# A change to a kernel

A Trainium2 kernel in raw Bass. Each change is traced through the code before it is run; then its result is given, and at the end why.

## The inputs

From the reference program:

~~~python
kernel_name = 'mk_early_fusion_d1_tok_img512_r4_073b1d'
~~~

The reference program's inputs, by name, type and shape:

~~~text
x: float32 [16, 3, 176, 208]
txt: float32 [16, 128, 128]
L0_tok_W: float32 [128, 768]
L0_tok_b: float32 [128]
L0_tok_cls_token: float32 [1, 1, 128]
L0_tok_pos_emb: float32 [1, 144, 1]
L0_attn_in_w: float32 [512, 128]
L0_attn_in_b: float32 [512]
L0_attn_conv_w: float32 [256, 1, 4]
L0_attn_conv_b: float32 [256]
L0_attn_xp_w: float32 [288, 256]
L0_attn_xp_b: float32 [288]
L0_attn_dt_w: float32 [256, 256]
L0_attn_dt_b: float32 [256]
L0_attn_A_log: float32 [256, 16]
L0_attn_D_skip: float32 [256]
L0_attn_out_w: float32 [128, 256]
L0_attn_out_b: float32 [128]
L0_attn_ln_g: float32 [128]
L0_attn_ln_b: float32 [128]
L0_ffn_Wr: float32 [128, 8]
L0_ffn_W1: float32 [8, 128, 512]
L0_ffn_b1: float32 [8, 512]
L0_ffn_W2: float32 [8, 512, 128]
L0_ffn_b2: float32 [8, 128]
~~~

## The kernel

This version passes the check below. Parts that the changes do not touch are left out, as marked.

~~~python
from contextlib import ExitStack
import concourse.bass as bass
from concourse import mybir
ALU = mybir.AluOpType
ACT = mybir.ActivationFunctionType
AX = mybir.AxisListType
F32 = mybir.dt.float32
BF16 = mybir.dt.bfloat16
I32 = mybir.dt.int32
P = 128
B = 16
NPATCH = 143
# ... lines 13 to 16 left out
NS = 16
KC = 4
E = 8
FT = 4
# ... lines 21 to 38 left out
REST = T - HEAD
SEG = REST + 1
QUAD = 4
# ... lines 42 to 45 left out
def each_batch(eng, body):
    body(0, 0, True)
    body(1, 1, True)
    with eng.Fori(1, B // 2) as i:
        for s in range(2):
            body(i * 2 + s, s, False)
def pipelined(eng, *steps):
    lag = max(g for _, g in steps)
    start = lag + 2 + lag % 2
    def turn(i):
        for body, g in steps:
            if 0 <= i - g < B:
                body(i - g, (i - g) % 2)
    for i in range(start):
        turn(i)
    with eng.Fori(start // 2, B // 2) as k:
        for p in range(2):
            for body, g in steps:
                body(k * 2 + (p - g), (p - g) % 2)
    for i in range(B, B + lag):
        turn(i)
def freed(eng, sem, b, back, per=1):
    if not isinstance(b, int):
        eng.wait_ge(sem, b * per + (1 - back) * per)
    elif b >= back:
        eng.wait_ge(sem, min(b + 1 - back, B) * per)
def nothing(*_):
    pass
def build_program(nc, patches, txt, tokw, tok_rows, tok_cols, vecs, inw, convw, xpw, xprow, xpb, dtw, alog, outw, wr,
# ... lines 75 to 78 left out
    bc_tab = [nc.dram_tensor(f"bc_tab{g}", [NS, 2, QUAD, REST], F32, kind="Internal").ap() for g in range(B // QUAD)]
    dt_tab = [nc.dram_tensor(f"dt_tab{g}", [P * NH, 2, QUAD, REST], F32, kind="Internal").ap()
              for g in range(B // QUAD)]
    carry_tab = nc.dram_tensor("carry_tab", [P * PAIRS, CARRY], F32, kind="Internal").ap()
    with ExitStack() as ctx:
        def sb(name, shape, dt=F32):
            return ctx.enter_context(nc.sbuf_tensor(name, shape, dt))
        def sem(name):
            return ctx.enter_context(nc.semaphore(name))
# ... lines 88 to 91 left out
        work = sb("work", [P, WORK])
# ... lines 93 to 131 left out
        class Scratch:
            def __init__(self, off=B * T):
                self.off = off
            def take(self, *shape, **kw):
                size = 1
                for d in shape:
                    size *= d
                v = view(work, self.off, *shape, **kw)
                self.off += size if kw.get("dtype") != BF16 else size // 2
                assert self.off <= WORK, self.off
                return v
            def two(self, *shape, **kw):
                return [self.take(*shape, **kw) for _ in range(2)]
# ... lines 145 to 148 left out
        stage_done = [sem(f"stage{k}_done") for k in range(3)]
# ... lines 150 to 152 left out
        passed = sem("passed")
        def apart(eng):
            eng.sem_inc(passed, 1)
        block = ctx.enter_context(nc.Block())
        class Norm:
            def __init__(self, name, src, dst, src_ok, m):
                self.src, self.dst, self.src_ok, self.turn = src, dst, src_ok, (self, 1)
                self.mean, self.cent, self.sq, self.var, self.log, self.rstd, self.out = (
                    sem(f"{name}_{n}") for n in ("mean", "cent", "sq", "var", "log", "rstd", "out"))
                self.sqb, self.logb, self.rsb = m.two(T), m.two(T), m.two(T)
            def pe_mean(self, b, s):
# ... lines 164 to 166 left out
                pe.matmul(bank[5][:, 0:T], meanm[:, :], row(self.src, b), start=True, stop=True).then_inc(self.mean, 1)
# ... lines 168 to 177 left out
            def act_rstd(self, b, s):
                act = nc.scalar
                act.wait_ge(self.var, b + 1)
                act.activation(self.logb[s], bank[6][:, 0:T], ACT.Ln, bias=vec[:, V_EPS:V_EPS + 1]).then_inc(
# ... lines 182 to 185 left out
            def dve_center(self, b, s):
                dve = nc.vector
                dve.wait_ge(self.mean, b + 1)
                dve.tensor_tensor(row(self.dst, b), row(self.src, b), bank[5][:, 0:T], ALU.subtract).then_inc(
# ... lines 190 to 194 left out
        (consts_in, late_in, tok_mm, tok_ev, in_mm, in_ev, conv_tap, conv_ok, c_exp, c_log, c_sig, x_ok, pads_ok,
         nvec_ok, negA_exp, negA_ok, h_saved) = (
            sem(n) for n in ("consts_in", "late_in", "tok_mm", "tok_ev", "in_mm", "in_ev", "conv_tap", "conv_ok",
                             "c_exp", "c_log", "c_sig", "x_ok", "pads_ok", "nvec_ok", "negA_exp", "negA_ok",
                             "h_saved"))
        batch_in = [sem(f"batch_in{s}") for s in range(2)]
# ... lines 201 to 204 left out
        tokr_s = m.take(P, rows=3)
        tokc_s = m.take(TI, rows=3)
# ... lines 207 to 214 left out
        (w_mm, w_ev, bias_ok, xp_mm, bcf_ev, dt_mm, dt_abs, dt_exp, dt_log, dt_relu, dt_ser, dt_mask, dt_sel, dt_ok,
         dtx_ok, xph_ok, y_ok) = (sem(n) for n in (
             "w_mm", "w_ev", "bias_ok", "xp_mm", "bcf_ev", "dt_mm", "dt_abs", "dt_exp", "dt_log", "dt_relu",
             "dt_ser", "dt_mask", "dt_sel", "dt_ok", "dtx_ok", "xph_ok", "y_ok"))
        bc_kept = [sem(f"bc_kept{s}") for s in range(2)]
        dt_kept = sem("dt_kept")
        drel = m.two(NH, T)
        dser, dmask = m.take(NH, T), m.take(NH, T, dtype=I32)
        bcf = [view(work, WORK - (2 - i) * T, T, rows=32) for i in range(2)]
        def steps_pe(pe):
# ... lines 225 to 238 left out
            def rows(b, s):
                freed(pe, bcf_ev, b, 1)
                apart(pe)
# ... lines 242 to 256 left out
        def steps_act(act):
# ... lines 258 to 267 left out
            def sp_a(b, s):
                act.wait_ge(dt_mm, b + 1)
                apart(act)
                for h in range(NH):
                    a = nc.scalar.activation(both(dt, b)[:, h, :], bank[(4, 7)[h]][:, 0:T], ACT.Abs,
                                             bias=dt_bias[:, h:h + 1])
                a.then_inc(dt_abs, 1)
            def sp_e(b, s):
                act.wait_ge(dt_abs, b + 1)
                apart(act)
                nc.scalar.activation(both(dt, b), both(dt, b), ACT.Exp, scale=-1.0).then_inc(dt_exp, 1)
            def sp_l(b, s):
                act.wait_ge(dt_exp, b + 1)
                freed(act, dt_ok, b, 2)
                apart(act)
                nc.scalar.activation(dlog[s], both(dt, b), ACT.Ln, bias=1.0).then_inc(dt_log, 1)
            def rows(b, s):
                act.wait_ge(xp_mm, b + 1)
                if not (isinstance(b, int) and b < 2):
                    act.wait_ge(bc_kept[s], b * 24 - s * 24)
                nc.scalar.activation(bcf[s], bank[1][0:32, 0:T], ACT.Identity, bias=xph[:, :],
# ... lines 289 to 295 left out
        def steps_dve(dve):
# ... lines 297 to 321 left out
            def series_end(b, s):
# ... lines 323 to 329 left out
                apart(dve)
                nc.vector.copy_predicated(dlog[s], dmask, dser).then_inc(dt_sel, 1)
            def total(b, s):
                dve.wait_ge(dt_sel, b + 1)
                dve.wait_ge(dt_relu, NH * b + NH)
                apart(dve)
                nc.vector.tensor_tensor(both(dt, b), dlog[s], drel[s], ALU.add).then_inc(dt_ok, 1)
            def times_x(b, s):
                dve.wait_ge(dt_ok, b + 1)
                apart(dve)
                nc.vector.tensor_tensor(both(dtx, b), both(dt, b), both(xs, b), ALU.mult).then_inc(dtx_ok, 1)
            return setup, relu, series, series_end, total, times_x
        def start_sync(sp):
# ... lines 343 to 348 left out
            def keep_rows(b):
                s, g, j = b % 2, b // QUAD, b % QUAD
                sp.wait_ge(bcf_ev, b + 1)
                sp.dma_start(bc_head[:, b, :], bcf[s][:, 0:HEAD]).then_inc(bc_kept[s], 16)
                for a in range(2):
                    sp.dma_start(bc_tab[g][:, a, j, :], bcf[s][a * NS:(a + 1) * NS, HEAD:T]).then_inc(bc_kept[s], 16)
            def keep_dt(b):
                g, j = b // QUAD, b % QUAD
# ... lines 357 to 389 left out
        def start_act(act):
            for dst, src in EARLY:
                act.dma_start(dst, src).then_inc(consts_in, 16)
# ... lines 393 to 398 left out
            def pad(b, s):
                act.wait_ge(in_mm, b + 1)
                freed(act, conv_ok, b, 2)
                for h in range(NH):
                    a = nc.scalar.activation(xpad[s][:, h, KC - 1:], bank[2 + h][:, 0:T], ACT.Identity,
                                             bias=vec[:, V_INB + h:V_INB + h + 1])
                a.then_inc(in_ev, 1)
            def c_e(b, s):
                act.wait_ge(conv_ok, b + 1)
                apart(act)
                nc.scalar.activation(both(dtx, b), both(xs, b), ACT.Exp, scale=-1.0).then_inc(c_exp, 1)
            def c_l(b, s):
                act.wait_ge(c_exp, b + 1)
                apart(act)
                nc.scalar.activation(both(dtx, b), both(dtx, b), ACT.Ln, bias=1.0).then_inc(c_log, 1)
            def c_s(b, s):
                act.wait_ge(c_log, b + 1)
                apart(act)
                nc.scalar.activation(both(dtx, b), both(dtx, b), ACT.Exp, scale=-1.0).then_inc(c_sig, 1)
            setup, sp_a, sp_e, sp_l, rows, skip = steps_act(act)
            pipelined(act, (c_e, 5), (norm_in.act_square, 1), (c_l, 5), (evict, 0), (c_s, 5), (pad, 3),
                      (norm_in.act_rstd, 1), (setup, 6), (sp_a, 6), (rows, 6), (sp_e, 6), (sp_l, 6),
                      (skip, 9))
        def start_dve(dve):
            for s in range(2):
                nc.vector.memset(xpad[s][:, :, 0:KC - 1], 0.0).then_inc(pads_ok, 1)
            dve.wait_ge(consts_in, 16 * len(EARLY))
            nc.vector.tensor_scalar(nvec[:, :], vec[:, V_INB:V_INB + 2 * NH], -1.0, None, ALU.mult).then_inc(nvec_ok, 1)
            dve.wait_ge(pads_ok, 2)
            def conv(b, s):
                dve.wait_ge(in_ev, b + 1)
                for k in range(KC):
                    for h in range(NH):
                        tap = convw_s[:, h * KC + k:h * KC + k + 1]
                        x_k, to = xpad[s][:, h, k:k + T], both(xs, b)[:, h, :]
                        if k == 0:
                            a = nc.vector.tensor_scalar(to, x_k, tap, vec[:, V_CB + h:V_CB + h + 1], ALU.mult,
                                                        ALU.add)
                        else:
                            dve.wait_ge(conv_tap, b * 7 + (NH * k + h - 1))
                            a = nc.vector.scalar_tensor_tensor(to, x_k, tap, to, ALU.mult, ALU.add)
                        a.then_inc(conv_ok if k == KC - 1 and h == NH - 1 else conv_tap, 1)
            def silu(b, s):
                dve.wait_ge(c_sig, b + 1)
                apart(dve)
                nc.vector.tensor_tensor(both(xs, b), both(xs, b), both(dtx, b), ALU.mult).then_inc(x_ok, 1)
            setup, relu, series, series_end, total, times_x = steps_dve(dve)
            pipelined(dve, (relu, 7), (norm_in.dve_scale, 3), (series, 7), (norm_in.dve_center, 1),
                      (series_end, 7), (conv, 4), (total, 7), (silu, 5), (times_x, 7), (setup, 6))
        def start_pool(pool):
            for dst, src in LATE:
                pool.dma_start(dst, src).then_inc(late_in, 16)
        m = Scratch(0)
        s_rowB, s_rowC = m.two(PAIRS // 2 * B * HEAD)
        s_mask = m.take(QUAD * SEG)
# ... lines 454 to 459 stand in the diff
        at += PAIRS * CARRY
        s_max, s_live, s_ones, s_cnt = (view(first, at + i * PAIRS, PAIRS) for i in range(4))
        at += 4 * PAIRS
        s_tab = view(first, at, PAIRS + 3)
        at += PAIRS + 3
        s_below = view(first, at, P)
        at += P
        s_mine = view(first, at, CARRY)
        at += CARRY
        s_col = view(first, at, 16)
        s_idx = view(first, at + 16, 4, dtype=I32)
        s_jI = view(first, at + 20, 4, dtype=I32)
        at += 24
        live = view(first, at, PAIRS, rows=1, dtype=I32)
        at += PAIRS
        assert at <= 2 * KT * TI + KT * P + 2 * NH * T
# ... lines 476 to 482 stand in the diff
        packed = [sem(f"scan_packed{g}") for g in range(B // QUAD)]
        (s_set, s_masked, s_apad, s_flag, s_flagged, s_base, s_list, s_listed, s_tabbed, s_mine_in, s_skip) = (
            sem(n) for n in ("scan_set", "scan_mask", "scan_apad", "scan_flag", "scan_flagged", "scan_base", "scan_list",
                             "scan_listed", "scan_tabbed", "scan_mine", "scan_skip"))
        ROWS = [(0, 1), (1, 2), (2, 4), (4, 8), (8, 16)]
        K_FIRST, K_LOOP = NS, NS + B // 2 + B // QUAD
        REGION = [0, 1, 2, 0]
        LIST_HOT, LIST_ALL = 5, 16
        def until(eng, name, value):
            if not isinstance(value, int) or value > 0:
                eng.wait_ge(S[name], value)
        class Head:
            def __init__(self, n):
                self.k = self.n = n
                self.w, self.L = n % 4, n % 2
                self.clips, self.used = 2 * n + 2, n + 1
            def flat(self, buf):
                return buf[:, 0:B * NH * HEAD]
            body = flat
            def decays(self, buf):
                return self.flat(buf).rearrange("p (s t) -> p s t", t=HEAD)[:, :, 1:]
            def half(self, buf, q):
                n = B * NH * HEAD // 2
                return buf[:, q * n:(q + 1) * n]
            def log_half(self, buf, h):
                return self.flat(buf).rearrange("p (b h t) -> p b h t", h=NH, t=HEAD)[:, :, h, :]
            def both(self, arr):
                return arr[:, :, :, 0:HEAD]
            def tokens(self, arr, q):
                return arr[:, q * (B // 2):(q + 1) * (B // 2), :, 0:HEAD]
            def row(self, rows):
                return rows[:, self.n * B * HEAD:(self.n + 1) * B * HEAD].rearrange(
                    "p (b o t) -> p b o t", b=B, o=1).to_broadcast([P, B, NH, HEAD])
            def tail(self, a):
                return s_carry[:, self.n, :, a * B:(a + 1) * B].rearrange("p h b -> p b h")
            def last(self, buf):
                return self.flat(buf).rearrange("p (b h t) -> p b h t", h=NH, t=HEAD)[:, :, :, HEAD - 1]
        class Rest:
            def flat(self, buf):
                return buf
            def seg(self, buf):
                return buf.rearrange("p (s t) -> p s t", t=SEG)
            def body(self, buf):
                return self.seg(buf)[:, :, 1:]
            decays = body
            def pads(self, buf):
                return self.seg(buf)[:, :, 0]
        class First(Rest):
# ... lines 531 to 542 left out
            def by_half(self, buf):
                return buf.rearrange("p (b h t) -> p b h t", h=NH, t=SEG)
# ... lines 545 to 550 left out
        class Pack(Rest):
            def __init__(self, k, g, clips, chunk, w):
# ... lines 553 to 555 left out
                self.last = isinstance(k, int) and k == K_LOOP - 1
            def part(self, arr, a):
                return arr[:, self.region * QUAD:(self.region + 1) * QUAD, :, :].rearrange("p b h t -> p (b h t)")[
                    :, a * QUAD * REST:(a + 1) * QUAD * REST].rearrange("p (b t) -> p b t", b=QUAD)
            def sums(self, h, q):
                return bank[(4 if h and self.last else 6) + q][:, 0:2 * REST]
            def tail(self, a):
                return s_mine[:, a * B + self.g * QUAD:a * B + (self.g + 1) * QUAD]
        def packs(s):
            return [Pack(s * QUAD + (K_LOOP + g), g, s * 8 + (64 + 2 * g), s * 16 + (34 + 4 * g), g)
                    for g in range(B // QUAD)]
        def tiles():
# ... lines 568 to 575 left out
            assert (len(found), clips, chunk) == (K_LOOP, 64, 34)
# ... lines 577 to 588 left out
        def scan_sync(sp):
            sp.wait_ge(stage_done[0], 4)
            for s in range(2):
                sp.wait_ge(bc_kept[s], 24 * B)
# ... lines 593 to 597 left out
            def first_rows(g):
                for a, rows in enumerate((s_rowB, s_rowC)):
                    at = g // 2 * (NS // 2 * n) + g % 2 * QUAD * REST
                    sp.dma_start(rows[:, at:at + QUAD * REST], bc_tab[g][0, a].rearrange(
                        "j t -> (j t)").partition_broadcast(P)).then_inc(first_in[g], 16)
            until(sp, "src", NS // 2)
# ... lines 604 to 606 left out
            until(sp, "ltail", NS)
# ... lines 608 to 611 left out
            until(sp, "src", NS)
# ... lines 613 to 615 left out
        def scan_pe(pe):
# ... lines 617 to 626 left out
            def add_head(x):
# ... lines 628 to 632 left out
                for q in range(2):
                    mm = nc.tensor.matmul(bank[6 + q][:, 0:B * HEAD], ident[:, :], x.half(s_w[x.w], q),
                                          start=False, stop=(x.k == NS - 1))
                mm.then_inc(S["ysum"], 1)
            def add_first(x):
# ... lines 638 to 644 left out
                for q in range(2):
                    nc.tensor.matmul(bank[6 + q][:, 0:NH * REST], ident[:, :],
                                     x.body(s_w[x.w])[:, q * NH:(q + 1) * NH, :], start=False,
                                     stop=True).then_inc(S["ysum"], 1)
            def add_pack(x):
                def before(h, q):
                    if x.last and h:
                        until(pe, "added", x.chunk - 2)
                        until(pe, "decay", x.k + 1)
                    else:
                        until(pe, "added", x.chunk + (2 * h + q - 1))
                    b = x.g * QUAD + 2 * q
                    nc.tensor.matmul(x.sums(h, q), ident[:, :], xs[:, b:b + 2, h, HEAD:], start=True,
                                     stop=False)
                def add(h, q):
                    nc.tensor.matmul(x.sums(h, q), s_sel[h],
                                     x.body(s_w[x.w])[:, 2 * q:2 * q + 2, :], start=False,
                                     stop=True).then_inc(S["ysum"], 1)
                before(0, 0)
                before(0, 1)
                if x.last:
                    before(1, 0)
                    before(1, 1)
                until(pe, "out", x.k + 1)
                for q in range(2):
                    add(0, q)
                for q in range(2):
                    if not x.last:
                        before(1, q)
                    add(1, q)
            for x in tiles():
                if x.k == K_FIRST:
                    until(pe, "added", 2)
                    base()
                    listed(LIST_HOT)
                if x.k == K_FIRST + 1:
                    until(pe, "picked", NH)
                (add_head if x.k < K_FIRST else add_first if isinstance(x, First) else add_pack)(x)
            def slot(s):
                listed(s * LIST_ALL + (LIST_ALL + LIST_HOT))
                pe.wait_ge(s_list, s * LIST_ALL + 2 * LIST_ALL)
                until(pe, "picked", s * NH + 2 * NH)
                for x in packs(s):
                    add_pack(x)
            more_slots(pe, slot)
        def scan_act(act):
            act.wait_ge(h_saved, 16)
            def decay(x):
                until(act, "logsum", x.k + 1)
                until(act, "state", x.k)
                apart(act)
# ... lines 696 to 705 stand in the diff
            def state_tail(x):
                until(act, "state", x.k + 1)
                nc.scalar.copy(x.tail(1), x.last(s_w[x.w])).then_inc(S["htail"], 1)
            def state_pads(x, used, mine):
                if mine is None:
                    until(act, "htail", 1)
                else:
                    act.wait_ge(s_mine_in, mine)
                until(act, "ysum", used)
                apart(act)
                nc.scalar.copy(x.pads(s_w[x.w]), x.tail(1)).then_inc(S["wpad"], 1)
            def put_head(x):
                until(act, "ysum", x.used)
                for q in range(2):
                    nc.scalar.copy(x.tokens(xs, q), bank[6 + q][:, 0:B * HEAD].rearrange(
                        "p (b h t) -> p b h t", h=NH, t=HEAD)).then_inc(S["added"], 1)
            def put_first(x, q):
                until(act, "ysum", x.chunk + (q + 15))
                nc.scalar.copy(xs[:, 2 * x.i + q, :, HEAD:], bank[6 + q][:, 0:NH * REST].rearrange(
                    "p (h t) -> p h t", h=NH)).then_inc(S["added"], 1)
            def put_pack(x, h):
                for q in range(2):
                    until(act, "ysum", x.chunk + (2 * h + q + 15))
                    apart(act)
                    b = x.g * QUAD + 2 * q
                    nc.scalar.copy(xs[:, b:b + 2, h, HEAD:], x.sums(h, q).rearrange(
                        "p (b t) -> p b t", b=2)).then_inc(S["added"], 1)
            def put(x, part):
                if isinstance(x, First):
                    put_first(x, part)
                elif isinstance(x, Pack):
                    put_pack(x, part)
                elif part == 0 and x.k == NS - 1:
                    put_head(x)
            X = tiles()
# ... lines 741 to 746 stand in the diff
                decay(X[k])
                if 1 <= k <= NS:
                    state_tail(X[k - 1])
                if k + 1 < K_LOOP and k + 1 >= K_FIRST:
                    state_pads(X[k + 1], X[k - 3].used, 16 if isinstance(X[k + 1], Pack) else None)
                if k >= 2 and isinstance(X[k - 2], Pack):
                    put(X[k - 2], 1)
                if k + 1 < K_LOOP:
# ... lines 755 to 760 stand in the diff
                    put(X[k - 1], 1)
            put(X[K_LOOP - 1], 0)
            put(X[K_LOOP - 1], 1)
            def slot(s):
                Y = packs(s)
# ... lines 766 to 776 stand in the diff
                put(Y[QUAD - 1], 0)
                put(Y[QUAD - 1], 1)
            more_slots(act, slot)
        def scan_dve(dve):
            dve.wait_ge(h_saved, 16)
            nc.vector.memset(s_mask, 1.0).then_inc(s_set, 1)
            dve.wait_ge(s_set, 1)
            x = Head(0)
            for buf in (s_mask, psA):
                nc.vector.memset(x.flat(buf).rearrange("p (s t) -> p s t", t=HEAD)[:, :, 0:1], 0.0).then_inc(s_set, 1)
            nc.vector.memset(s_ones, 1.0).then_inc(s_set, 1)
            nc.vector.memset(s_tab[:, PAIRS + 2:PAIRS + 3], 1.0).then_inc(s_set, 1)
            nc.vector.tensor_copy(s_carry[:, :, :, 2 * B], negA[:, :, :].rearrange("p h n -> p n h")).then_inc(s_set, 1)
            nc.vector.tensor_copy(s_tab[:, PAIRS + 1:PAIRS + 2], lane[:, 0:1]).then_inc(s_set, 1)
            dve.wait_ge(s_set, 7)
            nc.vector.tensor_scalar(tri[:, :], lowx[:, :], s_tab[:, PAIRS + 1:PAIRS + 2], None, ALU.is_gt).then_inc(
                s_set, 1)
            dve.wait_ge(s_set, 8)
            def clip(x, mine=None, filled=None):
                until(dve, "decay", x.k)
                if isinstance(x, Pack):
                    dve.wait_ge(s_mine_in, mine)
                    nc.vector.tensor_copy(x.pads(psU), x.tail(0)).then_inc(S["clip"], 1)
                    dve.wait_ge(packed[x.g], filled)
                    nc.vector.tensor_scalar(x.body(psU), x.part(dt, 0), s_mine[:, 2 * B:2 * B + 1], LOG_FLOOR,
                                            ALU.mult, ALU.max).then_inc(S["clip"], 1)
                    return
                if isinstance(x, First):
                    until(dve, "ltail", 1)
                    nc.vector.tensor_copy(x.pads(psU), x.tail(0)).then_inc(S["clip"], 1)
                for h in range(NH):
                    nc.vector.tensor_scalar(x.log_half(psU, h), x.both(dt)[:, :, h, :], negA[:, h, x.n:x.n + 1],
                                            LOG_FLOOR, ALU.mult, ALU.max).then_inc(S["clip"], 1)
            def log_sum(x):
                until(dve, "clip", x.clips)
                until(dve, "gate", x.k - 1)
                if isinstance(x, Head):
                    until(dve, "ltail", x.k - 1)
                elif isinstance(x.k, int) and x.k < K_FIRST + 2:
# ... lines 816 to 826 stand in the diff
                if pad is not None:
                    until(dve, "wpad", pad)
                nc.vector.tensor_tensor_scan(x.flat(s_w[x.w]), x.flat(psA), x.flat(s_w[x.w]), 0.0, ALU.mult,
                                             ALU.add).then_inc(S["state"], 1)
            def set_mask():
                until(dve, "logsum", NS)
                nc.vector.memset(Head(0).flat(s_mask).rearrange("p (s t) -> p s t", t=HEAD)[:, :, 0:1], 1.0).then_inc(
                    s_masked, 1)
                dve.wait_ge(s_masked, 1)
                nc.vector.memset(Rest().seg(s_mask)[:, :, 0:1], 0.0).then_inc(s_masked, 1)
                dve.wait_ge(s_masked, 2)
            def set_pads():
                until(dve, "state", NS)
                nc.vector.memset(Rest().seg(psA)[:, :, 0:1], 0.0).then_inc(s_apad, 1)
            def count_live():
                until(dve, "ltail", NS)
                nc.vector.tensor_reduce(s_max, s_carry.rearrange("p n h w -> p (n h) w")[:, :, 0:B], AX.X,
                                        ALU.max).then_inc(s_flag, 1)
                dve.wait_ge(s_flag, 1)
                nc.vector.tensor_scalar(s_live, s_max, S_GONE, None, ALU.is_gt).then_inc(s_flag, 1)
                dve.wait_ge(s_flag, 2)
                nc.vector.memset(s_live[:, 0:NH], 0.0).then_inc(s_flag, 1)
                dve.wait_ge(s_flag, 3)
                nc.vector.tensor_tensor_scan(s_tab[:, 0:PAIRS], s_ones, s_live, 0.0, ALU.mult, ALU.add).then_inc(
                    s_flag, 1)
            def flag_slots():
                dve.wait_ge(s_base, 1)
                nc.vector.tensor_copy(s_tab[:, PAIRS:PAIRS + 1], bank[7][:, L_BASE:L_BASE + 1]).then_inc(s_flag, 1)
                nc.vector.tensor_scalar(live, lowx[0:1, 1:PAIRS + 1], bank[7][0:1, L_ALL:L_ALL + 1], None,
                                        ALU.is_lt).then_inc(s_flagged, 1)
            def col(i):
                return s_col[:, i:i + 1]
            def list_hot(slot_no, done):
                base = s_tab[:, PAIRS:PAIRS + 1]
                nc.vector.scalar_tensor_tensor(col(X_LO), slot_no, -128.0, base, ALU.mult, ALU.add).then_inc(s_list, 1)
                nc.vector.scalar_tensor_tensor(col(X_POS), slot_no, 128.0, s_tab[:, PAIRS + 1:PAIRS + 2], ALU.mult,
                                               ALU.add).then_inc(s_list, 1)
                dve.wait_ge(s_list, done + 2)
                nc.vector.tensor_tensor(col(X_HI), col(X_LO), s_tab[:, PAIRS - 1:PAIRS], ALU.add).then_inc(s_list, 1)
                dve.wait_ge(s_list, done + 3)
                nc.vector.tensor_scalar(s_below, lowx[:, :], col(X_HI), None, ALU.is_lt).then_inc(s_list, 1)
                dve.wait_ge(s_list, done + 4)
                nc.vector.scalar_tensor_tensor(s_hot, lowx[:, :], col(X_LO), s_below, ALU.is_ge, ALU.mult).then_inc(
                    s_list, 1)
            def list_rest(done, listed):
                dve.wait_ge(s_listed, listed)
                found = bank[7][:, L_LIST:L_LIST + PAIRS + 3]
                base, at, one = (found[:, PAIRS + i:PAIRS + i + 1] for i in range(3))
                def step(i, ins):
                    ins.then_inc(s_list, 1)
                    dve.wait_ge(s_list, done + (LIST_HOT + i))
                step(1, nc.vector.tensor_tensor(col(X_R), col(X_POS), base, ALU.subtract))
                step(2, nc.vector.tensor_scalar(s_cnt, found[:, 0:PAIRS], col(X_R), None, ALU.is_le, ALU.add,
                                                accum_out=col(X_J)))
                step(3, nc.vector.tensor_scalar(col(X_JV), col(X_J), PAIRS - 1.0, None, ALU.min))
                step(4, nc.vector.tensor_copy(s_jI[:, 0:1], col(X_JV)))
                step(5, nc.vector.tensor_scalar(s_idx[:, 1:2], s_jI[:, 0:1], 1, None, ALU.logical_shift_right))
                step(6, nc.vector.tensor_scalar(s_jI[:, 1:2], s_jI[:, 0:1], 1, None, ALU.bitwise_and))
                step(7, nc.vector.tensor_copy(col(X_H), s_jI[:, 1:2]))
                step(8, nc.vector.scalar_tensor_tensor(s_idx[:, 0:1], at, float(NH), col(X_H), ALU.mult, ALU.add))
                step(9, nc.vector.scalar_tensor_tensor(s_idx[:, 2:3], at, float(PAIRS), col(X_JV), ALU.mult, ALU.add))
                step(10, nc.vector.scalar_tensor_tensor(col(X_T), col(X_H), 512.0, at, ALU.mult, ALU.add))
                step(11, nc.vector.scalar_tensor_tensor(col(X_V), one, 1024.0, col(X_T), ALU.mult, ALU.add))
            def list_sel():
                for h in range(NH):
                    nc.vector.tensor_scalar(s_sel[h], lowx[:, :], 1024.0 + 512.0 * h, col(X_V), ALU.add,
                                            ALU.is_equal).then_inc(S["picked"], 1)
            X = tiles()
# ... lines 895 to 901 stand in the diff
                        set_mask()
                    log_sum(X[k + 1])
                if k == K_FIRST + 1:
                    list_rest(0, 1)
                state(X[k], k + 1 - K_FIRST if k >= K_FIRST else None)
                if k == NS - 2:
                    count_live()
                if k == NS - 1:
                    set_pads()
                if k == K_FIRST:
                    flag_slots()
                    dve.wait_ge(s_flag, 5)
                    list_hot(lowx[:, 0:1], 0)
                if k == K_FIRST + 1:
                    list_sel()
            def slot(s):
                Y = packs(s)
                done = s * LIST_ALL + LIST_ALL
                mine, filled = s * 16 + 32, s * 32 + 64
                until(dve, "added", s * 16 + 34)
                list_hot(lowx[:, bass.ds(s + 1, 1)], done)
                list_rest(done, s + 2)
                list_sel()
# ... lines 925 to 931 stand in the diff
                    state(Y[i], s * 4 + (13 + i))
            more_slots(dve, slot)
        def scan_pool(pool):
            def source_head(x):
                pool.wait_ge(rows_in[[i for i, (lo, hi) in enumerate(ROWS) if lo <= x.n < hi][0]], 32)
                if x.k >= 4:
                    until(pool, "ysum", x.k - 3)
                nc.gpsimd.tensor_tensor(
                    x.flat(s_w[x.w]).rearrange("p (b h t) -> p b h t", h=NH, t=HEAD), dtx[:, :, :, 0:HEAD],
                    x.row(s_rowB), ALU.mult).then_inc(S["src"], 1)
            def source_first(x, used):
                pool.wait_ge(first_in[x.i // 2], 32)
                until(pool, "ysum", used)
                nc.gpsimd.tensor_tensor(x.by_half(s_w[x.w])[:, :, :, 1:], x.both(dtx), x.row(s_rowB),
                                        ALU.mult).then_inc(S["src"], 1)
            def source_pack(x, used, filled):
                pool.wait_ge(packed[x.g], filled)
                until(pool, "ysum", used)
# ... lines 950 to 955 stand in the diff
                w = x.flat(s_w[x.w]).rearrange("p (b h t) -> p b h t", h=NH, t=HEAD)
                nc.gpsimd.tensor_tensor(w, w, x.row(s_rowC), ALU.mult).then_inc(S["out"], 1)
            def out_first(x):
                until(pool, "state", x.k + 1)
                w = x.by_half(s_w[x.w])[:, :, :, 1:]
                nc.gpsimd.tensor_tensor(w, w, x.row(s_rowC), ALU.mult).then_inc(S["out"], 1)
            def out_pack(x):
                until(pool, "state", x.k + 1)
                apart(pool)
                w = x.body(s_w[x.w])
                nc.gpsimd.tensor_tensor(w, w, x.part(dtx, 1), ALU.mult).then_inc(S["out"], 1)
            def gather_mine():
                pool.indirect_dma_start(s_mine, None, carry_tab, bass.IndirectOffsetOnAxis(
                    ap=s_idx[:, 2:3], axis=0)).then_inc(s_mine_in, 16)
            def gather(g):
                n, r = 2 * QUAD * REST, REGION[g]
                for arr, tab, i in ((dt, dt_tab[g], 0), (dtx, bc_tab[g], 1)):
                    pool.indirect_dma_start(
                        arr[:, r * QUAD:(r + 1) * QUAD, :, :].rearrange("p b h t -> p (b h t)")[:, 0:n], None,
                        tab.rearrange("r a j t -> r (a j t)"), bass.IndirectOffsetOnAxis(
                            ap=s_idx[:, i:i + 1], axis=0)).then_inc(packed[g], 16)
            X = tiles()
            def source(k):
                x = X[k]
                if isinstance(x, Head):
                    source_head(x)
                elif isinstance(x, First):
                    source_first(x, X[k - 4].used)
                else:
                    source_pack(x, X[k - 4].used, 32)
            def output(x):
                (out_head if isinstance(x, Head) else out_first if isinstance(x, First) else out_pack)(x)
            def region_read(k):
                until(pool, "clip", X[k].clips)
# ... lines 990 to 1000 stand in the diff
                    pool.wait_ge(s_tabbed, 16)
                    pool.wait_ge(dt_kept, 32 * B)
                    gather_mine()
                    region_read(K_FIRST + 1)
                    gather(0)
                if k == K_FIRST + 3:
                    region_read(K_FIRST + 3)
                    gather(1)
                if k == K_FIRST + 5:
                    region_read(K_FIRST + 6)
                    gather(2)
                if k == K_FIRST + 6:
                    until(pool, "out", K_FIRST + 6)
                    gather(3)
            output(X[K_LOOP - 1])
            def slot(s):
                Y = packs(s)
                filled = s * 32 + 64
                pool.wait_ge(s_list, s * LIST_ALL + 2 * LIST_ALL)
                until(pool, "added", s * 16 + 34)
                apart(pool)
                gather_mine()
                for g in range(3):
# ... lines 1024 to 1029 stand in the diff
                        out_pack(Y[i - 1])
                    if i == 1:
                        until(pool, "out", Y[0].k + 1)
                        apart(pool)
                        gather(3)
                out_pack(Y[QUAD - 1])
            more_slots(pool, slot)
        (z_mm, z_exp, z_log, z_sig, z_gate, yz_ok, o_mm, o_ok, aff_ok, h2_ok, lg_mm, lg_ev, h_back) = (
            sem(n) for n in ("z_mm", "z_exp", "z_log", "z_sig", "z_gate", "yz_ok", "o_mm", "o_ok", "aff_ok", "h2_ok",
                             "lg_mm", "lg_ev", "h_back"))
        m = Scratch()
        zsig = m.two(NH, T)
        lg = view(dt[:, :, :, :].rearrange("p b h t -> p (b h t)"), B * T, B, T, rows=E)
        norm1, norm2 = Norm("norm_blk", oT, oT, o_ok, m), Norm("norm_moe", hT, xn, h2_ok, m)
        norm1.turn, norm2.turn = (norm2, 2), (norm1, -1)
        def block_pe(pe):
            def z(b, s):
                freed(pe, z_gate, b, 2)
                for h in range(NH):
                    mm = nc.tensor.matmul(bank[2 * s + h][:, 0:T], inw_s[:, (NH + h) * P:(NH + h + 1) * P],
                                          row(xn, b), start=True, stop=True)
                mm.then_inc(z_mm, 1)
            def outproj(b, s):
                pe.wait_ge(yz_ok, b + 1)
                freed(pe, o_ok, b, 1)
                for k in range(NH):
                    mm = nc.tensor.matmul(bank[4][:, 0:T], outw_s[:, k, :], both(dtx, b)[:, k, :],
                                          start=(k == 0), stop=(k == NH - 1))
                mm.then_inc(o_mm, 1)
            def logits(b, s):
                pe.wait_ge(norm2.out, b + 1)
                freed(pe, lg_ev, b, 1)
                nc.tensor.matmul(bank[7][0:E, 0:T], wr_s[:, :], row(xn, b), start=True, stop=True).then_inc(lg_mm, 1)
            pipelined(pe, (norm1.pe_mean, 5), (outproj, 4), (z, 0), (norm2.pe_mean, 6), (norm1.pe_var, 5),
                      (logits, 7), (norm2.pe_var, 6))
        def block_act(act):
            nc.scalar.preload_act_table_set("natural_log_exp_and_others")
            def z_e(b, s):
                act.wait_ge(z_mm, b + 1)
                freed(act, z_gate, b, 2)
                for h in range(NH):
                    a = nc.scalar.activation(zsig[s][:, h, :], bank[2 * s + h][:, 0:T], ACT.Exp, scale=-1.0,
                                             bias=nvec[:, NH + h:NH + h + 1])
                a.then_inc(z_exp, 1)
            def z_l(b, s):
                act.wait_ge(z_exp, b + 1)
                nc.scalar.activation(zsig[s], zsig[s], ACT.Ln, bias=1.0).then_inc(z_log, 1)
# ... lines 1077 to 1084 left out
        def block_dve(dve):
            def gate(b, s):
# ... lines 1087 to 1100 left out
            pipelined(dve, (norm1.dve_scale, 6), (affine, 6), (gate, 2), (norm1.dve_center, 5), (residual, 4),
                      (norm2.dve_center, 6), (norm2.dve_scale, 7))
        def block_pool(pool):
            def add(b, s):
                pool.wait_ge(aff_ok, b + 1)
                apart(pool)
                nc.gpsimd.tensor_tensor(row(hT, b), row(hT, b), row(oT, b), ALU.add).then_inc(h2_ok, 1)
            def gate_y(b, s):
                pool.wait_ge(z_gate, b + 1)
                apart(pool)
# ... lines 1111 to 1116 left out
        lg_moved, rt_thr, rt_pe, rt_dve, rt_act, probs_mm, probs_cp, probs_in, b2_in, w_in = (
            sem(n) for n in ("lg_moved", "rt_thr", "rt_pe", "rt_dve", "rt_act", "probs_mm", "probs_cp", "probs_in",
                             "b2_in", "w_in"))
        C = {n: sem(f"slot_{n}") for n in ("made", "base", "first", "diff", "step", "mm", "count", "idx")}
# ... lines 1121 to 1130 left out
        tin = {"x": m.take(UNIT), "h": m.take(UNIT)}
        gath = [m.take(TPU, ROW) for _ in range(3)]
# ... lines 1133 to 1135 left out
        probs_t = m.take(KB, B, E)
        iota = m.take(UNIT)
        reach = m.two(UNIT)
        diff = m.take(T + 1)
        counted = m.take(T)
# ... lines 1141 to 1144 left out
        idx = m.take(TILES, dtype=I32)
# ... lines 1146 to 1160 left out
        t_cp, t_mm, t_ev, t_st = ({n: sem(f"rows_{w}_{n}") for n in "xh"} for w in ("cp", "mm", "ev", "st"))
        source = {"x": xn[:, :, :].rearrange("p b t -> p (b t)"), "h": work[:, 0:B * T]}
        target = {"x": x_rows, "h": out}
        def group_cp(pool, i, n=UNIT):
            for a in "xh":
                if not (isinstance(i, int) and i == 0):
                    pool.wait_ge(t_mm[a], i)
                    apart(pool)
                nc.gpsimd.tensor_copy(tin[a][:, 0:n], source[a][:, bass.ds(i * UNIT, n)]).then_inc(t_cp[a], 1)
# ... lines 1170 to 1242 left out
        def route_act(act):
# ... lines 1244 to 1246 left out
            nc.scalar.activation(prob, lgr, ACT.Exp, bias=col(C_NEG), accum_out=col(C_SUM)).then_inc(rt_act, 1)
# ... lines 1248 to 1267 left out
        def route_dve(dve):
# ... lines 1269 to 1288 left out
            did(nc.vector.tensor_reduce(col(C_MAX), lgr, AX.X, ALU.max))
            dve.wait_ge(rt_pe, 1)
            did(nc.vector.tensor_reduce(rowe, bank[4][0:1, 0:P].rearrange("p (e b) -> p e b", e=E), AX.X,
# ... lines 1292 to 1302 left out
            def step(i):
# ... lines 1304 to 1315 left out
                nc.vector.tensor_reduce(col(C_THR), sm[:, C_THR - 3:C_THR + 1], AX.X, ALU.max).then_inc(rt_thr, 1)
# ... lines 1317 to 1329 left out
        M = {n: sem(f"moe_{n}") for n in ("tr", "xe", "hid", "gelu", "out", "bias", "scaled")}
        gathered = [sem(f"gathered{i}") for i in range(3)]
        scattered = [sem(f"scattered{i}") for i in range(2)]
# ... lines 1333 to 1390 left out
        def moe_pe(pe):
# ... lines 1392 to 1405 left out
            def outputs(u, js):
                if u >= 2:
                    pe.wait_ge(M["bias"], u - 1)
# ... lines 1409 to 1436 left out
        def moe_act(act):
# ... lines 1438 to 1442 left out
            def gelu(u):
                if u >= 2:
                    act.wait_ge(M["out"], u - 1)
                for f in range(FT):
                    act.wait_ge(M["hid"], FT * u + f + 1)
                    nc.scalar.activation(hid[u % 2][:, f, :], bank[f][:, 0:UNIT], ACT.Gelu,
                                         bias=vec[:, V_B1 + u // 2 * FT + f:V_B1 + u // 2 * FT + f + 1]).then_inc(
# ... lines 1450 to 1455 left out
        def moe_dve(dve):
            def weigh(u):
# ... lines 1458 to 1460 left out
                nc.vector.tensor_tensor(
                    oute[u % 2], bank[5 + u % 2][:, 0:UNIT].rearrange("p (j c) -> p j c", c=P),
                    b2_s[:, u // 2:u // 2 + 1, :].to_broadcast([P, TPU, P]), ALU.add).then_inc(M["bias"], 1)
                dve.wait_ge(M["bias"], u + 1)
# ... lines 1465 to 1597 left out
~~~

## The check

Each version is built for the chip and then run in the instruction-level simulator with its race detector on. The run must end, and the outputs must be finite and agree with the reference within bounds. A version can fail by a data race, a semaphore race, a deadlock, NaN or inf, wrong values, a read of memory that it has not written, or a refusal by the build. The simulator fills memory that was never written with NaN and refuses most reads of bytes that still belong to an earlier tile.

## Change 1, to the kernel above

~~~diff
--- before.py
+++ after.py
@@ -454,6 +454,7 @@
         s_w = [m.take(QUAD * SEG) for _ in range(4)]
         s_hot = m.take(P)
         s_sel = m.two(P)
+        s_G = m.take(QUAD * SEG)
         s_L = [view(first, i * QUAD * SEG, QUAD * SEG) for i in range(2)]
         at = 2 * QUAD * SEG
         s_carry = view(first, at, NS, NH, CARRY)
@@ -476,7 +477,7 @@
         psA, psG, psU = (psum[:, i * 1024:(i + 1) * 1024] for i in range(3))
         L_BASE, L_ALL, L_LIST = 280, 281, 288
         X_LO, X_HI, X_POS, X_R, X_J, X_JV, X_H, X_T, X_V = range(9)
-        S = {n: sem(f"scan_{n}") for n in ("clip", "src", "out", "logsum", "inp", "state", "decay", "gate", "ltail",
+        S = {n: sem(f"scan_{n}") for n in ("clip", "src", "out", "logsum", "inp", "state", "decay", "gate", "lift", "ltail",
                                            "htail", "wpad", "ysum", "added", "picked")}
         rows_in = [sem(f"scan_rows{i}") for i in range(5)]
         first_in = [sem(f"scan_first{g}") for g in range(B // QUAD)]
@@ -696,10 +697,15 @@
                 nc.scalar.activation(x.decays(psA), x.decays(psU), ACT.Exp).then_inc(S["decay"], 1)
             def gate(x):
                 until(act, "logsum", x.k + 1)
-                until(act, "inp", x.k)
+                until(act, "lift", x.k)
                 apart(act)
                 nc.scalar.activation(x.body(psG), x.body(s_L[x.L]), ACT.Tanh, scale=0.5,
                                      bias=vec[:, V_LE:V_LE + 1]).then_inc(S["gate"], 1)
+            def lift(x):
+                until(act, "gate", x.k + 1)
+                until(act, "inp", x.k)
+                apart(act)
+                nc.scalar.activation(x.body(s_G), x.body(psG), ACT.Identity, bias=1.0).then_inc(S["lift"], 1)
             def log_tail(x):
                 until(act, "logsum", x.k + 1)
                 nc.scalar.copy(x.tail(0), x.last(s_L[x.L])).then_inc(S["ltail"], 1)
@@ -741,6 +747,9 @@
             act.wait_ge(s_set, 6)
             gate(X[0])
             log_tail(X[0])
+            for s in range(2):
+                act.wait_ge(bc_kept[s], 24 * B)
+            lift(X[0])
             for k in range(K_LOOP):
                 if k == K_FIRST:
                     act.wait_ge(s_apad, 1)
@@ -755,6 +764,8 @@
                     gate(X[k + 1])
                 if k + 1 < NS:
                     log_tail(X[k + 1])
+                if k + 1 < K_LOOP:
+                    lift(X[k + 1])
                 if k:
                     put(X[k - 1], 0)
                 if k and isinstance(X[k - 1], First):
@@ -766,11 +777,13 @@
                 mine = s * 16 + 32
                 state_pads(Y[0], Y[0].used - 16, mine)
                 gate(Y[0])
+                lift(Y[0])
                 for i in range(QUAD):
                     decay(Y[i])
                     if i + 1 < QUAD:
                         state_pads(Y[i + 1], Y[i + 1].used - 16, mine)
                         gate(Y[i + 1])
+                        lift(Y[i + 1])
                     if i:
                         put(Y[i - 1], 0)
                         put(Y[i - 1], 1)
@@ -816,11 +829,6 @@
                     until(dve, "ltail", NS)
                 nc.vector.tensor_tensor_scan(x.flat(s_L[x.L]), x.flat(s_mask), x.flat(psU), 0.0, ALU.mult,
                                              ALU.add).then_inc(S["logsum"], 1)
-            def gated(x):
-                until(dve, "gate", x.k + 1)
-                until(dve, "src", x.k + 1)
-                nc.vector.scalar_tensor_tensor(x.body(s_w[x.w]), x.body(psG), 1.0, x.body(s_w[x.w]), ALU.add,
-                                               ALU.mult).then_inc(S["inp"], 1)
             def state(x, pad=None):
                 until(dve, "decay", x.k + 1)
                 until(dve, "inp", x.k + 1)
@@ -895,7 +903,6 @@
             clip(X[0])
             log_sum(X[0])
             for k in range(K_LOOP):
-                gated(X[k])
                 if k + 1 < K_LOOP:
                     clip(X[k + 1], 16, 32)
                     if k + 1 == K_FIRST:
@@ -925,7 +932,6 @@
                 clip(Y[0], mine, filled)
                 log_sum(Y[0])
                 for i in range(QUAD):
-                    gated(Y[i])
                     if i + 1 < QUAD:
                         clip(Y[i + 1], mine, filled)
                         log_sum(Y[i + 1])
@@ -950,6 +956,11 @@
                 apart(pool)
                 nc.gpsimd.tensor_tensor(x.body(s_w[x.w]), x.part(dt, 1), x.part(dtx, 0), ALU.mult).then_inc(
                     S["src"], 1)
+            def gated(x):
+                until(pool, "lift", x.k + 1)
+                until(pool, "src", x.k + 1)
+                apart(pool)
+                nc.gpsimd.tensor_tensor(x.body(s_w[x.w]), x.body(s_G), x.body(s_w[x.w]), ALU.mult).then_inc(S["inp"], 1)
             def out_head(x):
                 until(pool, "state", x.k + 1)
                 until(pool, "htail", x.k + 1)
@@ -990,11 +1001,10 @@
                 until(pool, "src", k + 1)
             source(0)
             for k in range(K_LOOP):
-                if k + 1 < K_FIRST:
-                    source(k + 1)
+                gated(X[k])
                 if k:
                     output(X[k - 1])
-                if K_FIRST <= k + 1 < K_LOOP:
+                if k + 1 < K_LOOP:
                     source(k + 1)
                 if k == K_FIRST + 2:
                     pool.wait_ge(s_list, LIST_ALL)
@@ -1024,6 +1034,7 @@
                     gather(g)
                 source_pack(Y[0], Y[0].used - 16, filled)
                 for i in range(QUAD):
+                    gated(Y[i])
                     if i + 1 < QUAD:
                         source_pack(Y[i + 1], Y[i + 1].used - 16, filled)
                     if i:
~~~

### Trace

**Step 1, hunks in order.**
- Hunk 1: `s_G = m.take(QUAD * SEG)`, a new SBUF buffer in `work` after `s_sel`.
- Hunk 2: new semaphore `scan_lift`.
- Hunk 3: ACT `gate` waits `lift` x.k where it waited `inp` x.k. New ACT `lift`: psG (PSUM) plus 1.0 into `s_G`.
- Hunk 4: ACT waits `bc_kept[0]`, `bc_kept[1]` at 24*B, then `lift(X[0])`.
- Hunk 5: `lift(X[k + 1])` after `log_tail`, before the puts.
- Hunk 6: lifts in ACT's `slot`.
- Hunks 7-9: DVE `gated` and its calls go.
- Hunk 10: Pool `gated`, `s_w = s_G * s_w`, increments `inp`.
- Hunk 11: Pool loop becomes gated(k), output(k-1), source(k+1); head sources used to precede outputs.
- Hunk 12: `gated(Y[i])` in Pool's `slot`.

**Step 2, space and shape of `s_G`.** `x.body(psG)` on a 1024-wide slice must match `x.body(s_L[x.L])` on a QUAD*SEG one, so QUAD*SEG is 1024 words, SEG 256, REST 255. `s_G` is 4 KiB per partition. It lies inside `work`, so the tensor's own size does not grow; only `assert self.off <= WORK` matters. WORK and HEAD are in omitted lines, so that sum cannot be formed. For heads the body is `buf[:, 0:B * NH * HEAD]`, which already fits the equal-sized `s_L`. Shapes agree for both kinds of tile.

**Step 3, who owned those bytes before?** Near the end of `work` lie `bcf[i]` at `WORK - (2 - i) * T`, written by ACT and read by the `keep_rows` DMAs. Each batch adds 3*16 = 48 to its parity's semaphore; 8 batches give 384 = 24*16, exactly the wait. Only the full total meets it, so all six-by-eight DMA reads have landed before `lift(X[0])`. SP waits on the same totals and issues the DMAs in the earlier stage, so ACT's wait closes no loop. Might `s_G` instead cover stage-0 scratch such as `drel`, `dser`, `dlog`? `lift(X[0])` follows `gate(X[0])`, which needs logsum 1, which needs `clip` of the finished `dt`; the printed `total` that makes `dt` waits `dt_sel` and `dt_relu`, behind the reads of that scratch. The exact layout is left out.

**Step 4, operand rules.** Page "PSUM — Partial Sum Buffer" of the Trainium skill says GpSimd cannot touch PSUM. Does the moved op? Pool's operands are `s_w` and `s_G`, both SBUF. ACT reads psG and writes SBUF. `ACT.Identity` with a bias is in use in `pad`, and `bias=1.0` in `c_l`. The op is legal, and (tanh+1)*w is the same arithmetic in fp32.

**Step 5, `s_G` and psG handshakes.** Trip k=0: gate(0) skips `until(lift, 0)`; lift(0) waits gate 1, skips inp 0; Pool gated(0) waits lift 1 and src 1, then inp is 1. ACT trip 0: gate(1) waits lift 1, so psG has been read; lift(1) waits gate 2 and inp 1, so `s_G` has been read by gated(0). A middle trip, k=20: gate(21) waits lift 21, lift(21) waits inp 21, which gated(20) gives. psG is now touched by ACT alone, so no engine pair meets in banks 2 and 3. One buffer suffices, since every overwrite waits for its reader.

**Step 6, does the chain deadlock?** Pool trip k: gated(k) needs lift(k), issued in ACT trip k-1, and src k+1 from Pool trip k-1. lift(k) in ACT trip k-1 needs gate(k), that needs logsum(k) from DVE trip k-1 before state(k-1), and inp k from Pool gated(k-1). Each arrow points to an earlier trip or earlier in the trip. output(k-1) needs state k and htail k: state(k-1) is in DVE trip k-1, `state_tail(X[k-1])` in ACT trip k after decay(k), whose needs are logsum k+1 and state k. No arrow returns to Pool trip k's later part.

**Step 7, the head reorder.** source(k+1) now comes after output(k-1). At k=3, source(4) waits ysum 1: output(0) ran in Pool trip 1. At k=14, source(15) waits ysum 12, from output(11) in trip 12. DVE does not wait for source(k+1) during trip k any longer. At k=15, source(16) after output(14) is the former order. The SP reloads wait `src` at NS//2 and NS; some of their companion waits are left out, but outputs now run earlier relative to sources, which only helps a reload of `s_rowC`.

**Step 8, ACT puts behind lift.** In trip 16, lift(17) waits inp 17 from Pool's gated(16); then `put(X[15], 0)` waits ysum, fed by output(15), next in Pool trip 16. PE's `until(pe, "added", 2)` and `base()` follow, then DVE's `flag_slots` after state(16). state(16) needs inp 17 only. Is there a ring through `s_base`? None: ACT's put does not wait for DVE's flags.

**Step 9, waits removed with DVE's `gated`.** DVE lost waits on gate k+1 and src k+1. `log_sum` keeps `until(dve, "gate", x.k - 1)`, so `s_L`, two deep, has been read by gate(k-2). `clip` keeps `decay` x.k for psU. `state` keeps `inp` x.k+1, and inp now carries src, because Pool's gated waited on it. Pads written by ACT's `state_pads` are column 0; gated writes columns 1 on. No hole shows.

**Step 10, gathers.** Pool trip 18: `region_read(17)` wants src 18, source(17) done in trip 16. Trip 21: src 23 is source(22), issued that trip before the gather. Trip 22: out 22 is output(21), issued that trip. Clips come from DVE trips not waiting for the gather that they gate. These placements are unchanged by the new order.

**Step 11, slots.** Counts entering slot 0: inp 28, lift 28, Y[0].k = 28. lift(Y[0]) waits gate 29 and inp 28; Pool gated waits lift 29 and src 29. At i=1 Pool: gated(Y[1]), source(Y[2]), out(Y[0]), gather(3); at i=2 source(Y[3]) has packed[3] coming. ACT lift(Y[i+1]) waits inp of Y[i], first in Pool's pass i. Last pass i=3 lifts nothing, and counts end at 32, matching slot 1. Same-engine Pool read of `s_w` after source is covered by `until(pool, "src", x.k + 1)`, which page "GPSIMD Engine Reference" of the Trainium skill calls for between cores.

**Step 12, after the scan.** The block's `z` matmuls write banks 0-3. The last lift precedes gated, state, out and ysum, so any stage fence after the final sums covers psG; the fence lines are left out.

**Step 13, weighing.** No fault is found in the printed lines. The riskiest new access is `lift`'s write of `s_G` over old stage bytes; the 24*B waits on `bc_kept` close it for `bcf`. Residual risk is the unseen size of `work`. The forecast is a pass.

Verdict before the run: it passes the check (chance of passing: 84 in 100).

### Result

The version passed the check. It also gave the right result on a Trainium2 chip.

## Why change 1 passed

A near version failed with a data race:

~~~text
RaceCondition: Single-core race (core 0)
WRITE(work) without proper synchronization with prior op READ(work) that updates bc_kept0 to 352, but this WRITE only waited on bc_kept0 >= 336. The prior op is SDMA packets on HWDGE queue of SP (qSPDynamicHW) engines 0,1,2,3,4,5,6,7,8,9,10,11,12,13,14,15 (#99 on engine 0).
Prior Instruction I-193 :  SP DMACopy wait:S[bcf_ev]>=15 out=[dt.float32@bc_head_set+238:[[272, 32], [1, 17]]] in=[dt.float32@work_set+14688:[[15232, 32], [1, 17]]] queue=qSPDynamicHW mode=Copy oob_is_err=True cce_op=AluOpType.bypass single_packet=False ant_dge_precooked=True  update:S[bc_kept0]+=16
[cut]
~~~

From that version to this one:

~~~diff
--- before.py
+++ after.py
@@ -748,4 +748,6 @@
             gate(X[0])
             log_tail(X[0])
+            for s in range(2):
+                act.wait_ge(bc_kept[s], 24 * B)
             lift(X[0])
             for k in range(K_LOOP):
~~~

The riskiest edit is `s_G = m.take(QUAD * SEG)`. With the message's row of 15232 words, HEAD 17 and T 272, the takes before it come to 8704 + 1024 + 4096 + 128 + 256 = 14208, so `s_G` is 14208 to 15232 and ends exactly at WORK. `bcf[0]` starts at 15232 - 544 = 14688. `lift(X[0])` writes 16*2*17 = 544 words, up to 14752, over the first 64 words of `bcf[0]`.

In the near version ACT's last wait on that semaphore was the one in `rows` for batch 14: 14*24 = 336. The SP DMA reading `work_set+14688` for that batch raises it to 352, so nothing ordered that read before the write. The write's instruction is cut; it is likely `lift(X[0])`, since the added lines stand just before it. They wait for 24*16 = 384 on both parities, the full total of eight batches of 48, so every read has landed. That only a full count proves landed data is stated by the Trainium skill on DMA; the race is the message's. Before change 1 the scan's scratch ended at 14208, below `bcf`.

The rest holds by handshakes: `until(act, "inp", x.k)` guards `s_G`, and `until(act, "lift", x.k)` guards psG.

The trace in hindsight. The forecast was right, and step 3 decided it: the 24*B wait before `lift(X[0])`. Two false steps. Step 7: "DVE does not wait for source(k+1) during trip k any longer"; it never did, since the removed wait was src k+1, which source(k) gives. Step 8: "state(16) needs inp 17 only"; it also waits decay 17 and wpad 1, both issued earlier in ACT's order than `lift(X[17])`, so no ring follows. Step 2's unformed sum is now 15232, exactly full, which settles step 13's doubt. Step 3's closing of the other scratch and step 12's fence rested on left-out lines; the pass fits both.

To carry over. When a new scratch buffer takes the tail of a shared region, find which earlier-stage DMAs still read those bytes; the safe check is that the new writer's engine waits for their full semaphore total, itself or behind an engine that has, not only for the last partial value its earlier stage needed.
